# DLRM tower tail: per-slice store-to-load chaining for the pair matrix, a new partition order for pairs and W_top1, and earlier layer-2 and output steps

A Trainium2 kernel in raw Bass, reviewed for correctness before it was run.

## The reference

~~~python
import numpy as np
import jax
import jax.numpy as jnp
def _softmax(x, axis=-1):
    return jax.nn.softmax(x, axis=axis)
def _gelu(x):
    return jax.nn.gelu(x, approximate=True)
def _silu(x):
    return jax.nn.silu(x)
def _sigmoid(x):
    return jax.nn.sigmoid(x)
def _layernorm(x, axis=-1, eps=1e-05):
    m = jnp.mean(x, axis=axis, keepdims=True)
    v = jnp.var(x, axis=axis, keepdims=True)
    return (x - m) / jnp.sqrt(v + eps)
def _scatter_add(tgt, idx, src, axis=0):
    return tgt.at[idx].add(src)
def _segment_sum(src, seg, n):
    return jax.ops.segment_sum(src, seg, n)
kernel_name = 'mk_dlrm_tower_d1_rec_r8_de08eb'
def setup_inputs(seed: int=0):
    np.random.seed(seed)
    _w = jnp.asarray
    def _rec_inputs():
        import jax
        import jax.numpy as jnp
        _tk = jax.random.key(seed)
        dense_ctx = jax.random.normal(jax.random.fold_in(_tk, 190), (512, 16), jnp.float32)
        ids = jnp.stack([jax.random.randint(jax.random.fold_in(_tk, 200 + f), (512,), 0, v, jnp.int32) for f, v in enumerate([1000, 1250, 1250, 125000, 12500, 1000, 12500, 12500, 12500, 12500, 1250, 1000, 1000, 1000, 1250, 12500, 1250, 1250, 1250, 12500, 12500, 1000, 1000, 1000, 1250, 1250, 1000, 1000, 1000, 1250, 1250, 1250])], axis=1)
        tbl_0 = 0.05 * jax.random.normal(jax.random.fold_in(_tk, 500 + 0), (1000, 128), jnp.float32)
        tbl_1 = 0.05 * jax.random.normal(jax.random.fold_in(_tk, 500 + 1), (1250, 128), jnp.float32)
        tbl_2 = 0.05 * jax.random.normal(jax.random.fold_in(_tk, 500 + 2), (1250, 128), jnp.float32)
        tbl_3 = 0.05 * jax.random.normal(jax.random.fold_in(_tk, 500 + 3), (125000, 128), jnp.float32)
        tbl_4 = 0.05 * jax.random.normal(jax.random.fold_in(_tk, 500 + 4), (12500, 128), jnp.float32)
        tbl_5 = 0.05 * jax.random.normal(jax.random.fold_in(_tk, 500 + 5), (1000, 128), jnp.float32)
        tbl_6 = 0.05 * jax.random.normal(jax.random.fold_in(_tk, 500 + 6), (12500, 128), jnp.float32)
        tbl_7 = 0.05 * jax.random.normal(jax.random.fold_in(_tk, 500 + 7), (12500, 128), jnp.float32)
        tbl_8 = 0.05 * jax.random.normal(jax.random.fold_in(_tk, 500 + 8), (12500, 128), jnp.float32)
        tbl_9 = 0.05 * jax.random.normal(jax.random.fold_in(_tk, 500 + 9), (12500, 128), jnp.float32)
        tbl_10 = 0.05 * jax.random.normal(jax.random.fold_in(_tk, 500 + 10), (1250, 128), jnp.float32)
        tbl_11 = 0.05 * jax.random.normal(jax.random.fold_in(_tk, 500 + 11), (1000, 128), jnp.float32)
        tbl_12 = 0.05 * jax.random.normal(jax.random.fold_in(_tk, 500 + 12), (1000, 128), jnp.float32)
        tbl_13 = 0.05 * jax.random.normal(jax.random.fold_in(_tk, 500 + 13), (1000, 128), jnp.float32)
        tbl_14 = 0.05 * jax.random.normal(jax.random.fold_in(_tk, 500 + 14), (1250, 128), jnp.float32)
        tbl_15 = 0.05 * jax.random.normal(jax.random.fold_in(_tk, 500 + 15), (12500, 128), jnp.float32)
        tbl_16 = 0.05 * jax.random.normal(jax.random.fold_in(_tk, 500 + 16), (1250, 128), jnp.float32)
        tbl_17 = 0.05 * jax.random.normal(jax.random.fold_in(_tk, 500 + 17), (1250, 128), jnp.float32)
        tbl_18 = 0.05 * jax.random.normal(jax.random.fold_in(_tk, 500 + 18), (1250, 128), jnp.float32)
        tbl_19 = 0.05 * jax.random.normal(jax.random.fold_in(_tk, 500 + 19), (12500, 128), jnp.float32)
        tbl_20 = 0.05 * jax.random.normal(jax.random.fold_in(_tk, 500 + 20), (12500, 128), jnp.float32)
        tbl_21 = 0.05 * jax.random.normal(jax.random.fold_in(_tk, 500 + 21), (1000, 128), jnp.float32)
        tbl_22 = 0.05 * jax.random.normal(jax.random.fold_in(_tk, 500 + 22), (1000, 128), jnp.float32)
        tbl_23 = 0.05 * jax.random.normal(jax.random.fold_in(_tk, 500 + 23), (1000, 128), jnp.float32)
        tbl_24 = 0.05 * jax.random.normal(jax.random.fold_in(_tk, 500 + 24), (1250, 128), jnp.float32)
        tbl_25 = 0.05 * jax.random.normal(jax.random.fold_in(_tk, 500 + 25), (1250, 128), jnp.float32)
        tbl_26 = 0.05 * jax.random.normal(jax.random.fold_in(_tk, 500 + 26), (1000, 128), jnp.float32)
        tbl_27 = 0.05 * jax.random.normal(jax.random.fold_in(_tk, 500 + 27), (1000, 128), jnp.float32)
        tbl_28 = 0.05 * jax.random.normal(jax.random.fold_in(_tk, 500 + 28), (1000, 128), jnp.float32)
        tbl_29 = 0.05 * jax.random.normal(jax.random.fold_in(_tk, 500 + 29), (1250, 128), jnp.float32)
        tbl_30 = 0.05 * jax.random.normal(jax.random.fold_in(_tk, 500 + 30), (1250, 128), jnp.float32)
        tbl_31 = 0.05 * jax.random.normal(jax.random.fold_in(_tk, 500 + 31), (1250, 128), jnp.float32)
        _rk = jax.random.fold_in(_tk, 7)
        W_top1 = 0.0441942 * jax.random.normal(jax.random.fold_in(_tk, 801), (512, 512), jnp.float32)
        W_top2 = 0.0441942 * jax.random.normal(jax.random.fold_in(_tk, 802), (512, 256), jnp.float32)
        W_top3 = 0.0625 * jax.random.normal(jax.random.fold_in(_tk, 803), (256, 1), jnp.float32)
        b_top1 = jnp.zeros((512,), jnp.float32)
        b_top2 = jnp.zeros((256,), jnp.float32)
        return (dense_ctx, ids, tbl_0, tbl_1, tbl_2, tbl_3, tbl_4, tbl_5, tbl_6, tbl_7, tbl_8, tbl_9, tbl_10, tbl_11, tbl_12, tbl_13, tbl_14, tbl_15, tbl_16, tbl_17, tbl_18, tbl_19, tbl_20, tbl_21, tbl_22, tbl_23, tbl_24, tbl_25, tbl_26, tbl_27, tbl_28, tbl_29, tbl_30, tbl_31, W_top1, b_top1, W_top2, b_top2, W_top3)
    dense_ctx, ids, tbl_0, tbl_1, tbl_2, tbl_3, tbl_4, tbl_5, tbl_6, tbl_7, tbl_8, tbl_9, tbl_10, tbl_11, tbl_12, tbl_13, tbl_14, tbl_15, tbl_16, tbl_17, tbl_18, tbl_19, tbl_20, tbl_21, tbl_22, tbl_23, tbl_24, tbl_25, tbl_26, tbl_27, tbl_28, tbl_29, tbl_30, tbl_31, W_top1, b_top1, W_top2, b_top2, W_top3 = _rec_inputs()
    def _L0_rec_setup():
        import jax, jax.numpy as jnp
        import numpy as np
        N_FEATS = 32
        EMBED_D = 128
        BATCH = 2048
        SELF_INTERACTION = False
        key = jax.random.key(seed)
        x = jax.random.normal(key, (BATCH, N_FEATS, EMBED_D), dtype=jnp.float32)
        return {'x': x}
    _L0_rec_all = _L0_rec_setup()
    _L0_rec_in = {k: v for k, v in _L0_rec_all.items() if k in ()}
    del _L0_rec_all
    return {'dense_ctx': dense_ctx, 'ids': ids, 'tbl_0': tbl_0, 'tbl_1': tbl_1, 'tbl_2': tbl_2, 'tbl_3': tbl_3, 'tbl_4': tbl_4, 'tbl_5': tbl_5, 'tbl_6': tbl_6, 'tbl_7': tbl_7, 'tbl_8': tbl_8, 'tbl_9': tbl_9, 'tbl_10': tbl_10, 'tbl_11': tbl_11, 'tbl_12': tbl_12, 'tbl_13': tbl_13, 'tbl_14': tbl_14, 'tbl_15': tbl_15, 'tbl_16': tbl_16, 'tbl_17': tbl_17, 'tbl_18': tbl_18, 'tbl_19': tbl_19, 'tbl_20': tbl_20, 'tbl_21': tbl_21, 'tbl_22': tbl_22, 'tbl_23': tbl_23, 'tbl_24': tbl_24, 'tbl_25': tbl_25, 'tbl_26': tbl_26, 'tbl_27': tbl_27, 'tbl_28': tbl_28, 'tbl_29': tbl_29, 'tbl_30': tbl_30, 'tbl_31': tbl_31, 'W_top1': W_top1, 'b_top1': b_top1, 'W_top2': W_top2, 'b_top2': b_top2, 'W_top3': W_top3}
def reference(dense_ctx, ids, tbl_0, tbl_1, tbl_2, tbl_3, tbl_4, tbl_5, tbl_6, tbl_7, tbl_8, tbl_9, tbl_10, tbl_11, tbl_12, tbl_13, tbl_14, tbl_15, tbl_16, tbl_17, tbl_18, tbl_19, tbl_20, tbl_21, tbl_22, tbl_23, tbl_24, tbl_25, tbl_26, tbl_27, tbl_28, tbl_29, tbl_30, tbl_31, W_top1, b_top1, W_top2, b_top2, W_top3):
    import jax
    import jax.numpy as jnp
    def _L0_rec_ref(x):
        import jax, jax.numpy as jnp
        import numpy as np
        N_FEATS = 32
        EMBED_D = 128
        BATCH = 2048
        SELF_INTERACTION = False
        B, N, D = x.shape
        dot = jnp.einsum('bnd,bmd->bnm', x, x)
        k = 0 if SELF_INTERACTION else 1
        iu, ju = jnp.triu_indices(N, k=k)
        flat = dot[:, iu, ju]
        return flat
    e = jnp.stack([tbl_0[ids[:, 0]], tbl_1[ids[:, 1]], tbl_2[ids[:, 2]], tbl_3[ids[:, 3]], tbl_4[ids[:, 4]], tbl_5[ids[:, 5]], tbl_6[ids[:, 6]], tbl_7[ids[:, 7]], tbl_8[ids[:, 8]], tbl_9[ids[:, 9]], tbl_10[ids[:, 10]], tbl_11[ids[:, 11]], tbl_12[ids[:, 12]], tbl_13[ids[:, 13]], tbl_14[ids[:, 14]], tbl_15[ids[:, 15]], tbl_16[ids[:, 16]], tbl_17[ids[:, 17]], tbl_18[ids[:, 18]], tbl_19[ids[:, 19]], tbl_20[ids[:, 20]], tbl_21[ids[:, 21]], tbl_22[ids[:, 22]], tbl_23[ids[:, 23]], tbl_24[ids[:, 24]], tbl_25[ids[:, 25]], tbl_26[ids[:, 26]], tbl_27[ids[:, 27]], tbl_28[ids[:, 28]], tbl_29[ids[:, 29]], tbl_30[ids[:, 30]], tbl_31[ids[:, 31]]], axis=1)
    z = _L0_rec_ref(e)
    z = z.reshape(z.shape[0], -1)
    h = jnp.concatenate([z, dense_ctx], axis=1)
    h = jnp.maximum(h @ W_top1 + b_top1, 0.0)
    h = jnp.maximum(h @ W_top2 + b_top2, 0.0)
    y = h @ W_top3
    return y
_drawn_inputs = setup_inputs
def setup_inputs(seed=0):
    import zlib
    import numpy as np
    out = dict(_drawn_inputs(seed))
    spreads = {'b_top1': (0.0, 0.1), 'b_top2': (0.0, 0.1)}
    factors = {}
    for name, (base, spread) in spreads.items():
        noise = np.random.default_rng([zlib.crc32(name.encode()), seed]).standard_normal(out[name].shape)
        drawn = base * np.exp(spread * noise) if base else spread * noise
        out[name] = jnp.asarray(drawn.astype(out[name].dtype))
    for name, factor in factors.items():
        out[name] = (out[name] * factor).astype(out[name].dtype)
    return out
~~~

## The kernel before

This version passed the check below.

~~~python
import concourse.bass as bass
from concourse import mybir
from contextlib import ExitStack
P = 128
B, F, D = 512, 32, 128
ROWS = [1000, 1250, 1250, 125000, 12500, 1000, 12500, 12500, 12500, 12500, 1250, 1000, 1000, 1000,
        1250, 12500, 1250, 1250, 1250, 12500, 12500, 1000, 1000, 1000, 1250, 1250, 1000, 1000,
        1000, 1250, 1250, 1250]
PICK = 14
PICKED = sorted(range(F), key=lambda f: (ROWS[f], f))[:PICK]
GATHERED = [f for f in range(F) if f not in PICKED]
SLOTS = GATHERED + PICKED
GF = len(GATHERED)
KR = [-(-ROWS[f] // P) for f in PICKED]
KRMAX = max(KR)
CHUNK0 = [sum(KR[:t]) for t in range(PICK + 1)]
STEPS = sorted(set(KR))
PIECE = 2
PIECES0 = KR[0] // PIECE
LOW_CUT, HOT_CUT = [4, 4, 2], [3]
def cut(k, sizes):
    at = [0]
    while at[-1] < k:
        at.append(min(k, at[-1] + sizes[min(len(at), len(sizes)) - 1]))
    return list(zip(at[:-1], at[1:]))
LOWS = [cut(KR[0], [PIECE])] + [cut(k, LOW_CUT) for k in KR[1:]]
LOW0 = [sum(len(p) for p in LOWS[:t]) for t in range(PICK + 1)]
BY_ACT = [2, 1, 2, 2, 2, 2, 2, 2, 2, 2, 2, 3, 3, 3]
ALONE = 2
TWOS = -(-PICK // 2)
ACT0 = [sum(BY_ACT[:t]) for t in range(PICK + 1)]
ACT_K0 = [KR[0] - BY_ACT[0]] + [0] * (PICK - 1)
DVE_K0 = [0] + BY_ACT[1:]
GRP, BLK = 64, 128
GROUPS, BLOCKS = B // GRP, B // BLK
TB, SUB = 4, 32
MORE = GF - 4 * TB
BANKS = 1 + BLK // SUB
NB = BLOCKS * BANKS
TILES = [TB if k % BANKS else MORE for k in range(NB)]
TILE0 = [sum(TILES[:k]) for k in range(NB + 1)]
TURNED = PICK - 1
TABLES_HELD, IDS_HELD, HOT, AWAY, ROWS_HELD = 3, 4, 16, 8, 4
CTX = 16
PAIR_K = 16
PC = F * PAIR_K // P
H1, H2 = 512, 256
N1, N2 = H1 // P, H2 // P
PARTS = [(0, 2), (2, 3), (3, 4)]
def build(nc, row_ids, pick_ids, tables, picked, context, w1, w2, small, y):
    f32, f32r, i32, i16 = mybir.dt.float32, mybir.dt.float32r, mybir.dt.int32, mybir.dt.int16
    ALU = mybir.AluOpType
    ACT = mybir.ActivationFunctionType
    ctx = ExitStack()
    with ctx:
        def sb(name, shape, dt):
            return ctx.enter_context(nc.sbuf_tensor(name, shape, dt))
        def pb(name):
            return ctx.enter_context(nc.psum_tensor(name, [P, B], f32))
        def sem(name):
            return ctx.enter_context(nc.semaphore(name))
        ident = sb("ident", [P, P], f32)
        id_sb = sb("id_sb", [P, 2, TILE0[NB]], i32)
        row_no = sb("row_no", [P, TILE0[NB]], i32)
        rows = sb("rows", [P, ROWS_HELD, TB, D], f32)
        emb = sb("emb", [P, B, F], f32)
        own_row_i = sb("own_row_i", [P, len(STEPS), KRMAX], i32)
        own_row = sb("own_row", [P, KR[0]], f32)
        less_row = sb("less_row", [P, len(STEPS), KRMAX], f32)
        pick_id = sb("pick_id", [P, IDS_HELD, B], i16)
        home = sb("home", [P, 2, 2 * F, BLK // 4], f32)
        table = home[:, :, :, :].rearrange("p i c g -> p (i c g)")[:, 0:TABLES_HELD * KRMAX * D].rearrange(
            "p (t n) -> p t n", t=TABLES_HELD)
        high = sb("high", [P, TABLES_HELD, KRMAX * D], f32r)
        low = sb("low", [P, TABLES_HELD, KRMAX * D], f32r)
        onehot = sb("onehot", [P, HOT, B], f32r)
        away = sb("away", [P, AWAY, B], mybir.dt.float16)
        dot_sb = home
        pairs = sb("pairs", [P, BLOCKS, 4, PC, BLK // 4], f32)
        w1_sb = sb("w1_sb", [P, PC, H1], f32)
        w2_sb = sb("w2_sb", [P, N1, H2], f32)
        small_sb = sb("small_sb", [P, N1 + 2 * N2], f32)
        h1 = sb("h1", [P, N1, B], f32)
        h2 = sb("h2", [P, N2, B], f32)
        y_row = sb("y_row", [1, B], f32)
        b1 = small_sb[:, 0:N1]
        b2 = small_sb[:, N1:N1 + N2]
        w3 = small_sb[:, N1 + N2:N1 + 2 * N2]
        turn_ps = [pb(f"turn_ps{i}") for i in range(2)]
        free_ps = [pb(f"free_ps{i}") for i in range(2)]
        two_ps = [ctx.enter_context(nc.psum_tensor(f"two_ps{i}", [P, 2, B], f32)) for i in range(2)]
        pick_ps = [two_ps[(TWOS - 1) % 2][:, i, :] for i in range(2)]
        dot_ps = [free_ps, [two_ps[TWOS % 2][:, i, :] for i in range(2)]]
        own_ps = dot_ps[0][0][:, 0:len(STEPS) * KRMAX].rearrange("p (i k) -> p i k", k=KRMAX)
        h1_ps = [[pick_ps[r % 2][:, BLK * n:BLK * (n + 1)] for n in range(N1)] for r in range(BLOCKS - 1)]
        h1_ps += [[bank[:, 0:BLK] for bank in (turn_ps[0], turn_ps[1], dot_ps[0][1], dot_ps[1][0])]]
        h2_ps = [[dot_ps[0][0][:, 2 * BLK * n:2 * BLK * (n + 1)] for n in range(N2)],
                 [pick_ps[1][:, BLK * n:BLK * (n + 1)] for n in range(N2)],
                 [bank[:, 0:BLK] for bank in (dot_ps[1][1], dot_ps[0][0])]]
        y_ps = [pick_ps[0][0:1, 0:2 * BLK], pick_ps[0][0:1, 2 * BLK:3 * BLK], pick_ps[1][0:1, 0:BLK]]
        last_dot_ps = [dot_ps[1][1], dot_ps[0][1]]
        LAST = BLOCKS - 1
        dot_out = [nc.dram_tensor(f"dot_out{r}", (4, F * (F + 1), BLK // 4), f32).ap() for r in range(BLOCKS)]
        row_ids_in = sem("row_ids_in")
        pick_ids_in = [sem(f"pick_ids_in{t}") for t in range(PICK)]
        piece_in = [sem(f"piece_in{j}") for j in range(PIECES0)]
        table_in = [sem(f"table_in{t}") for t in range(PICK)]
        context_in = sem("context_in")
        weights_in = sem("weights_in")
        rows_in = [sem(f"rows_in{i}") for i in range(ROWS_HELD)]
        stored = sem("stored")
        ident_ready = sem("ident_ready")
        own_rows_made = sem("own_rows_made")
        own_row_ready = sem("own_row_ready")
        less_row_ready = sem("less_row_ready")
        row_no_ready = sem("row_no_ready")
        high_ready = sem("high_ready")
        low_ready = sem("low_ready")
        onehot_dve = sem("onehot_dve")
        away_ready = sem("away_ready")
        onehot_act = sem("onehot_act")
        picked_done = sem("picked_done")
        pick_emb_ready = sem("pick_emb_ready")
        turned = sem("turned")
        emb_ready = sem("emb_ready")
        last_emb_dve = sem("last_emb_dve")
        dots = sem("dots")
        dots_act = sem("dots_act")
        dots_dve = sem("dots_dve")
        dots_stored = [sem(f"dots_stored{r}") for r in range(BLOCKS)]
        pairs_in = [sem(f"pairs_in{r}") for r in range(BLOCKS)]
        h1_done = sem("h1_done")
        h1_act = sem("h1_act")
        h1_dve = sem("h1_dve")
        h2_done = sem("h2_done")
        h2_act = sem("h2_act")
        h2_dve = sem("h2_dve")
        y_done = sem("y_done")
        y_copied = sem("y_copied")
        def width(t):
            return KR[t] * D
        def by_dve(t):
            return CHUNK0[t] - ACT0[t]
        def samples(part):
            r0, r1 = PARTS[part]
            return slice(BLK * r0, BLK * r1)
        def copy_dots(copy, grp, j):
            at = GRP // 4 * (grp % 2) + GRP // 8 * j
            return copy(dot_sb[:, grp // 2 % 2, :, at:at + GRP // 8],
                        dot_ps[grp % 2][j][:, :].rearrange("p (g c) -> p c g", c=2 * F))
        def dots_store(queue, r, s):
            queue.dma_start(dot_out[r][s, 0:F * F, :].rearrange("(a j) g -> a j g", j=F),
                            dot_sb[32 * s:32 * s + 32, r % 2, F * (s % 2):F * (s % 2) + F, :]
                            ).then_inc(dots_stored[r], 16)
        def pairs_load(queue, r, q):
            skewed = dot_out[r].rearrange("s (a x) g -> a s x g", x=F + 1)
            queue.dma_start(pairs[32 * q:32 * q + 32, r, :, :, :].rearrange("a s c g -> a s (c g)"),
                            skewed[:, :, 1 + PC * q:1 + PC * (q + 1), :].rearrange("a s c g -> a s (c g)")
                            ).then_inc(pairs_in[r], 16)
        def copy_last_emb(copy, half):
            out = emb[:, B - SUB:B, 8 * half:8 * half + 8].rearrange("p b (i f) -> p i b f", i=TB // 2)
            return copy(out, turn_ps[(NB - 1 + half) % 2][:, 0:2 * P].rearrange("p (i b f) -> p i b f", i=TB // 2, f=4))
        def copy_last_dots(copy, half):
            at = BLK // 4 - GRP // 8 + GRP // 16 * half
            return copy(dot_sb[:, LAST % 2, :, at:at + GRP // 16],
                        last_dot_ps[half][:, 0:B // 2].rearrange("p (g c) -> p c g", c=2 * F))
        block = ctx.enter_context(nc.Block())
        @block.sync
        def _(sp):
            def ids_load(t):
                if t >= IDS_HELD:
                    sp.wait_ge(onehot_dve, by_dve(t - IDS_HELD + 1))
                    sp.wait_ge(away_ready, ACT0[t - IDS_HELD + 1])
                sp.dma_start(pick_id[:, t % IDS_HELD, :], pick_ids[:, t, :]).then_inc(pick_ids_in[t], 16)
            def table_load(t):
                if t >= TABLES_HELD:
                    sp.wait_ge(low_ready, LOW0[t - TABLES_HELD + 1])
                sp.dma_start(table[:, t % TABLES_HELD, 0:width(t)],
                             picked[P * CHUNK0[t]:P * CHUNK0[t + 1], :].rearrange("(p k) d -> p (k d)", k=KR[t])
                             ).then_inc(table_in[t], 16)
            sp.dma_start(id_sb[:, :, :], row_ids).then_inc(row_ids_in, 16)
            first = picked[0:P * KR[0], :].rearrange("(p k) d -> p (k d)", k=KR[0])
            n = PIECE * D
            for j in range(PIECES0):
                sp.dma_start(table[:, 0, n * j:n * (j + 1)], first[:, n * j:n * (j + 1)]).then_inc(piece_in[j], 16)
            table_load(1)
            for t in range(2, PICK):
                ids_load(t)
                table_load(t)
            for r in range(BLOCKS):
                sp.dma_start(dot_out[r][:, F * F:F * F + CTX, :], context[r]).then_inc(context_in, 16)
            sp.dma_start(small_sb[:, :], small).then_inc(weights_in, 16)
            for c in (0, 2):
                sp.dma_start(w1_sb[:, c:c + 2, :], w1[:, c:c + 2, :]).then_inc(weights_in, 16)
            sp.dma_start(w2_sb[:, :, :], w2.rearrange("(c p) n -> p c n", p=P)).then_inc(weights_in, 16)
            sp.wait_ge(context_in, 16 * BLOCKS)
            def block_out(r):
                sp.wait_ge(dots_act, 2 * r + 2 + (r == LAST))
                sp.wait_ge(dots_dve, 2 * r + 2)
                for s in mine(r):
                    dots_store(sp, r, s)
            def block_in(r):
                sp.wait_ge(dots_stored[r], 64)
                for q in mine(r):
                    pairs_load(sp, r, q)
            def mine(r):
                return range(4 if r == 2 else 2)
            block_out(0)
            block_in(0)
            block_out(1)
            block_in(1)
            block_out(2)
            block_in(2)
            block_out(LAST)
            block_in(LAST)
            sp.wait_ge(y_copied, 2)
            sp.dma_start(y.rearrange("b o -> o b"), y_row[:, :]).then_inc(stored, 16)
            sp.wait_ge(stored, 16)
        @block.gpsimd
        def _(pool):
            for i, k in enumerate(STEPS):
                pool.iota(own_row_i[:, i, 0:k], [[1, k]], base=0, channel_multiplier=k).then_inc(own_rows_made, 1)
            pool.memset(ident[:, :], 0.0).then_inc(ident_ready, 1)
            pool.wait_ge(ident_ready, 1)
            pool.affine_select(out=ident[:, :], in_=ident[:, :], compare_op=ALU.not_equal, fill=1.0,
                               base=0, pattern=[[-1, P]], channel_multiplier=1).then_inc(ident_ready, 1)
            pool.wait_ge(row_no_ready, 1)
            for k in range(NB):
                if k >= ROWS_HELD:
                    pool.wait_ge(turned, k - ROWS_HELD + 1)
                for i in range(TILES[k]):
                    c = TILE0[k] + i
                    pool.indirect_dma_start(
                        rows[:, k % ROWS_HELD, i, :], None, tables,
                        bass.IndirectOffsetOnAxis(ap=row_no[:, c:c + 1], axis=0)
                    ).then_inc(rows_in[k % ROWS_HELD], 16)
        @block.vector
        def _(dve):
            def split_low(t, a, b):
                at = t % TABLES_HELD
                dve.tensor_tensor(low[:, at, a:b], table[:, at, a:b], high[:, at, a:b],
                                  ALU.subtract).then_inc(low_ready, 1)
            def make_onehots(t, k0, k1):
                i, k = STEPS.index(KR[t]), k0
                while t < ALONE and k < k1:
                    dve.tensor_scalar(onehot[:, CHUNK0[t] + k, :], pick_id[:, t, :], own_row[:, k:k + 1], None,
                                      ALU.is_equal).then_inc(onehot_dve, 1)
                    k += 1
                while k < k1:
                    c = CHUNK0[t] + k
                    n = min(k1 - k, HOT - c % HOT)
                    if c + n > HOT:
                        dve.wait_ge(picked_done, c + n - HOT)
                    ids = pick_id[:, t % IDS_HELD, :].unsqueeze(1).broadcast_to([P, n, B])
                    own = own_ps[:, i, k:k + n].unsqueeze(2).broadcast_to([P, n, B])
                    dve.tensor_tensor(onehot[:, c % HOT:c % HOT + n, :], ids, own, ALU.is_equal).then_inc(onehot_dve, n)
                    k += n
            def relu(out, sums, bias, n):
                return dve.tensor_scalar(out, sums, bias[:, n:n + 1], 0.0, ALU.add, ALU.max)
            def dots_out(grp):
                dve.wait_ge(dots, 2 * grp + 2)
                if grp >= 4:
                    dve.wait_ge(dots_stored[grp // 2 - 2], 64)
                copy_dots(dve.tensor_copy, grp, 1).then_inc(dots_dve, 1)
            dve.wait_ge(own_rows_made, len(STEPS))
            for i, k in enumerate(STEPS):
                dve.tensor_copy(own_ps[:, i, 0:k], own_row_i[:, i, 0:k]).then_inc(own_row_ready, 1)
            dve.tensor_copy(own_row[:, :], own_row_i[:, 0, 0:KR[0]]).then_inc(own_row_ready, 1)
            dve.wait_ge(row_ids_in, 16)
            dve.tensor_tensor(row_no[:, :], id_sb[:, 0, :], id_sb[:, 1, :].bitcast(f32), ALU.add).then_inc(row_no_ready, 1)
            dve.wait_ge(own_row_ready, len(STEPS) + 1)
            for i, k in enumerate(STEPS):
                dve.tensor_scalar(less_row[:, i, 0:k], own_ps[:, i, 0:k], -1.0, None, ALU.mult).then_inc(less_row_ready, 1)
            dve.wait_ge(pick_ids_in[0], 16)
            for j in range(PIECES0):
                make_onehots(0, PIECE * j, min(PIECE * (j + 1), KR[0] - BY_ACT[0]))
                dve.wait_ge(high_ready, j + 1)
                split_low(0, PIECE * D * j, PIECE * D * (j + 1))
            for t in range(1, PICK):
                dve.wait_ge(pick_ids_in[t], 16)
                hots = cut(KR[t] - BY_ACT[t], HOT_CUT if t >= ALONE else [3, KR[t]])
                if t < ALONE:
                    make_onehots(t, DVE_K0[t] + hots[0][0], DVE_K0[t] + hots[0][1])
                    hots = hots[1:]
                dve.wait_ge(high_ready, PIECES0 + t)
                if t >= TABLES_HELD:
                    dve.wait_ge(picked_done, CHUNK0[t - TABLES_HELD + 1])
                for i in range(max(len(hots), len(LOWS[t]))):
                    if i < len(LOWS[t]):
                        split_low(t, D * LOWS[t][i][0], D * LOWS[t][i][1])
                    if i < len(hots):
                        make_onehots(t, DVE_K0[t] + hots[i][0], DVE_K0[t] + hots[i][1])
            def relu1(r):
                dve.wait_ge(h1_done, r + 1)
                for n in range(N1):
                    last = relu(h1[:, n, BLK * r:BLK * (r + 1)], h1_ps[r][n], b1, n)
                last.then_inc(h1_dve, 1)
            for grp in range(GROUPS - 2):
                dots_out(grp)
            relu1(0)
            relu1(1)
            dots_out(GROUPS - 2)
            dve.wait_ge(turned, NB)
            copy_last_emb(dve.tensor_copy, 1).then_inc(last_emb_dve, 1)
            dve.wait_ge(dots, 2 * GROUPS)
            copy_last_dots(dve.tensor_copy, 0).then_inc(dots_dve, 1)
            relu1(2)
            for part in (0, 1):
                dve.wait_ge(h2_done, part + 1)
                for n in range(N2):
                    last = relu(h2[:, n, samples(part)], h2_ps[part][n], b2, n)
                last.then_inc(h2_dve, 1)
            for n in (1, 3):
                dve.wait_ge(h1_done, BLOCKS + n)
                relu(h1[:, n, samples(2)], h1_ps[LAST][n], b1, n).then_inc(h1_dve, 1)
            dve.wait_ge(h2_done, 4)
            relu(h2[:, 1, samples(2)], h2_ps[2][1], b2, 1).then_inc(h2_dve, 1)
        @block.scalar
        def _(act):
            def copy(out, in_):
                return act.activation(out, in_, ACT.Copy)
            def relu(out, sums, bias, n):
                return act.activation(out, sums, ACT.Relu, bias=bias[:, n:n + 1])
            def split_high(t):
                act.wait_ge(table_in[t], 16)
                if t >= TABLES_HELD:
                    act.wait_ge(picked_done, CHUNK0[t - TABLES_HELD + 1])
                at = t % TABLES_HELD
                copy(high[:, at, 0:width(t)], table[:, at, 0:width(t)]).then_inc(high_ready, 1)
            def away_from(t, n):
                i, m, k = STEPS.index(KR[t]), ACT0[t] + n, ACT_K0[t] + n
                if m >= AWAY:
                    act.wait_ge(onehot_act, m - AWAY + 1)
                act.activation(away[:, m % AWAY, :], pick_id[:, t % IDS_HELD, :], ACT.Abs,
                               bias=less_row[:, i, k:k + 1]).then_inc(away_ready, 1)
            def make_away(t):
                act.wait_ge(pick_ids_in[t], 16)
                for n in range(BY_ACT[t]):
                    away_from(t, n)
            def make_onehots(t):
                for m in range(ACT0[t], ACT0[t + 1]):
                    c = CHUNK0[t] + ACT_K0[t] - ACT0[t] + m
                    act.wait_ge(away_ready, m + 1)
                    if c >= HOT:
                        act.wait_ge(picked_done, c - HOT + 1)
                    act.activation(onehot[:, c % HOT, :], away[:, m % AWAY, :], ACT.Relu, bias=1.0, scale=-1.0
                                   ).then_inc(onehot_act, 1)
            def pick_out(two):
                t0, t1 = 2 * two, min(2 * two + 2, PICK)
                act.wait_ge(picked_done, CHUNK0[t1])
                copy(emb[:, :, GF + t0:GF + t1],
                     two_ps[two % 2][:, 0:t1 - t0, :].rearrange("p t b -> p b t")).then_inc(pick_emb_ready, 1)
            def emb_out(k):
                act.wait_ge(turned, k + 1)
                r, u = divmod(k, BANKS)
                if u == 0:
                    out = emb[:, BLK * r:BLK * (r + 1), 4 * TB:GF]
                    in_ = turn_ps[k % 2][:, 0:MORE * P].rearrange("p (f b) -> p b f", f=MORE)
                else:
                    b0 = BLK * r + SUB * (u - 1)
                    out = emb[:, b0:b0 + SUB, 0:4 * TB].rearrange("p b (i f) -> p i b f", i=TB)
                    in_ = turn_ps[k % 2][:, :].rearrange("p (i b f) -> p i b f", i=TB, f=4)
                copy(out, in_).then_inc(emb_ready, 1)
            def dots_out(grp):
                act.wait_ge(dots, 2 * grp + 1)
                if grp >= 4:
                    act.wait_ge(dots_stored[grp // 2 - 2], 64)
                copy_dots(copy, grp, 0).then_inc(dots_act, 1)
            for t in range(2):
                act.dma_start(pick_id[:, t, :], pick_ids[:, t, :]).then_inc(pick_ids_in[t], 16)
            for j in range(PIECES0):
                act.wait_ge(piece_in[j], 16)
                n = PIECE * D
                copy(high[:, 0, n * j:n * (j + 1)], table[:, 0, n * j:n * (j + 1)]).then_inc(high_ready, 1)
                if j == 1:
                    act.wait_ge(less_row_ready, len(STEPS))
                    act.wait_ge(pick_ids_in[0], 16)
                if 1 <= j <= BY_ACT[0]:
                    away_from(0, j - 1)
            make_onehots(0)
            split_high(1)
            make_away(1)
            make_onehots(1)
            make_away(2)
            split_high(2)
            for t in range(PICK):
                if t + 2 < PICK:
                    make_onehots(t + 2)
                if t % 2 or t == PICK - 1:
                    pick_out(t // 2)
                if t:
                    emb_out(t - 1)
                if t + 3 < PICK:
                    make_away(t + 3)
                    split_high(t + 3)
            def half_out(r):
                act.wait_ge(dots_act, 2 * r + 2)
                act.wait_ge(dots_dve, 2 * r + 2)
                for s in (2, 3):
                    dots_store(act, r, s)
            def half_in(r):
                act.wait_ge(dots_stored[r], 64)
                for q in (2, 3):
                    pairs_load(act, r, q)
            dots_out(0)
            dots_out(1)
            half_out(0)
            emb_out(TURNED)
            dots_out(2)
            dots_out(3)
            half_in(0)
            for k in range(TURNED + 1, NB - 5):
                emb_out(k)
            half_out(1)
            dots_out(4)
            dots_out(5)
            emb_out(NB - 5)
            emb_out(NB - 4)
            half_in(1)
            dots_out(6)
            emb_out(NB - 3)
            emb_out(NB - 2)
            dots_out(7)
            act.wait_ge(turned, NB)
            copy_last_emb(copy, 0).then_inc(emb_ready, 1)
            act.wait_ge(dots, 2 * GROUPS)
            copy_last_dots(copy, 1).then_inc(dots_act, 1)
            act.wait_ge(dots_dve, GROUPS)
            act.wait_ge(dots_act, GROUPS + 1)
            for s in (2, 3):
                dots_store(act, LAST, s)
            act.wait_ge(dots_stored[LAST], 64)
            for q in (2, 3):
                pairs_load(act, LAST, q)
            for n in (0, 2):
                act.wait_ge(h1_done, BLOCKS + n)
                relu(h1[:, n, samples(2)], h1_ps[LAST][n], b1, n).then_inc(h1_act, 1)
            act.wait_ge(y_done, 1)
            copy(y_row[:, 0:3 * BLK].rearrange("p (r g s) -> p r s g", r=3, s=4),
                 pick_ps[0][0:1, 0:3 * BLK].rearrange("p (r s g) -> p r s g", r=3, s=4)).then_inc(y_copied, 1)
            act.wait_ge(h2_done, 3)
            relu(h2[:, 0, samples(2)], h2_ps[2][0], b2, 0).then_inc(h2_act, 1)
            act.wait_ge(y_done, 2)
            copy(y_row[:, 3 * BLK:B].rearrange("p (g s) -> p s g", s=4),
                 y_ps[2].rearrange("p (s g) -> p s g", s=4)).then_inc(y_copied, 1)
        @block.tensor
        def _(pe):
            def pick(t):
                if t >= 4:
                    pe.wait_ge(pick_emb_ready, t // 2 - 1)
                at, out = t % TABLES_HELD, two_ps[t // 2 % 2][:, t % 2, :]
                for k in range(KR[t]):
                    c = CHUNK0[t] + k
                    for i, (first, _) in enumerate(LOWS[t]):
                        if k == first:
                            pe.wait_ge(low_ready, LOW0[t] + i + 1)
                    if 0 <= k - ACT_K0[t] < BY_ACT[t]:
                        pe.wait_ge(onehot_act, ACT0[t] + k - ACT_K0[t] + 1)
                    else:
                        pe.wait_ge(onehot_dve, by_dve(t) + k - DVE_K0[t] + 1)
                    pe.matmul(out, high[:, at, D * k:D * (k + 1)], onehot[:, c % HOT, :],
                              start=(k == 0), stop=False)
                    pe.matmul(out, low[:, at, D * k:D * (k + 1)], onehot[:, c % HOT, :],
                              start=False, stop=(k == KR[t] - 1)).then_inc(picked_done, 1)
            def turn(k):
                pe.wait_ge(rows_in[k % ROWS_HELD], 16 * sum(TILES[k % ROWS_HELD:k + 1:ROWS_HELD]))
                if k >= 2:
                    pe.wait_ge(emb_ready, k - 1)
                if k == NB - 1:
                    pe.wait_ge(emb_ready, k)
                for i in range(TILES[k]):
                    bank, at = k % 2, i
                    if k == NB - 1:
                        bank, at = (k + i // 2) % 2, i % 2
                    last = pe.transpose(turn_ps[bank][:, at * P:(at + 1) * P], rows[:, k % ROWS_HELD, i, :], ident[:, :])
                last.then_inc(turned, 1)
            def dot(grp, j):
                r, half = divmod(2 * grp + j, BANKS - 1)
                pe.wait_ge(emb_ready, BANKS * r + half + 2)
                if grp >= 2:
                    if j == 0:
                        pe.wait_ge(dots_act, grp - 1)
                    else:
                        pe.wait_ge(dots_dve, grp - 1)
                final = grp == GROUPS - 1 and j == 1
                if final:
                    pe.wait_ge(last_emb_dve, 1)
                    pe.wait_ge(dots_dve, grp)
                for i in range(GRP // 4):
                    g, h = divmod(i, 2)
                    b = GRP * grp + GRP // 2 * j + 2 * i
                    e = emb[:, b:b + 2, :].rearrange("p b f -> p (b f)")
                    bank = dot_ps[grp % 2][j]
                    if final:
                        bank, g = last_dot_ps[g // 4], g % 4
                    out = bank[64 * h:64 * h + 64, 64 * g:64 * g + 64]
                    last = pe.matmul(out, e, e, start=True, stop=True, tile_position=(0, 64 * h))
                last.then_inc(dots, 1)
            def dot_group(grp):
                dot(grp, 0)
                dot(grp, 1)
            def sum1(r, n):
                for c in range(PC):
                    last = pe.matmul(h1_ps[r][n], w1_sb[:, c, n * P:(n + 1) * P], pairs[:, r:r + 1, :, c, :],
                                     start=(c == 0), stop=(c == PC - 1))
                return last
            def layer1(r):
                pe.wait_ge(pairs_in[r], 64)
                for n in range(N1):
                    last = sum1(r, n)
                last.then_inc(h1_done, 1)
            def sum2(part, n, c):
                return pe.matmul(h2_ps[part][n], w2_sb[:, c, n * P:(n + 1) * P], h1[:, c, samples(part)],
                                 start=(c == 0), stop=(c == N1 - 1))
            def sum3(part):
                for c in range(N2):
                    last = pe.matmul(y_ps[part], w3[:, c:c + 1], h2[:, c, samples(part)],
                                     start=(c == 0), stop=(c == N2 - 1))
                return last
            pe.wait_ge(ident_ready, 2)
            for t in range(PICK):
                pick(t)
                if t:
                    turn(t - 1)
            pe.wait_ge(pick_emb_ready, TWOS)
            dot_group(0)
            dot_group(1)
            turn(TURNED)
            dot_group(2)
            dot_group(3)
            for k in range(TURNED + 1, NB - 5):
                turn(k)
            dot_group(4)
            dot_group(5)
            turn(NB - 5)
            turn(NB - 4)
            dot(6, 0)
            pe.wait_ge(weights_in, 64)
            layer1(0)
            layer1(1)
            turn(NB - 3)
            turn(NB - 2)
            dot(6, 1)
            dot(7, 0)
            pe.wait_ge(pairs_in[2], 64)
            pe.wait_ge(h1_dve, 1)
            sum1(2, 0)
            turn(NB - 1)
            sum1(2, 1)
            dot(7, 1)
            sum1(2, 2)
            sum1(2, 3).then_inc(h1_done, 1)
            pe.wait_ge(h1_dve, 2)
            pe.wait_ge(dots_act, GROUPS - 1)
            for n in range(N2):
                for c in range(N1):
                    last = sum2(0, n, c)
            last.then_inc(h2_done, 1)
            pe.wait_ge(h1_dve, 3)
            for n in range(N2):
                for c in range(N1):
                    last = sum2(1, n, c)
            last.then_inc(h2_done, 1)
            pe.wait_ge(pairs_in[LAST], 64)
            pe.wait_ge(emb_ready, NB)
            pe.wait_ge(dots_dve, GROUPS)
            pe.wait_ge(dots_act, GROUPS + 1)
            for n in range(N1):
                sum1(LAST, n).then_inc(h1_done, 1)
            pe.wait_ge(h2_dve, 2)
            sum3(0)
            sum3(1).then_inc(y_done, 1)
            for c in range(N1):
                if c % 2:
                    pe.wait_ge(h1_dve, BLOCKS + c // 2)
                else:
                    pe.wait_ge(h1_act, 1 + c // 2)
                for n in range(N2):
                    last = sum2(2, n, c)
                    if c == N1 - 1:
                        last.then_inc(h2_done, 1)
            pe.wait_ge(h2_act, 1)
            pe.wait_ge(h2_dve, 3)
            sum3(2).then_inc(y_done, 1)
def layout(inputs):
    import numpy as np
    ids = np.asarray(inputs["ids"])
    tbl = [np.asarray(inputs[f"tbl_{f}"]) for f in range(F)]
    start = np.cumsum([0] + [ROWS[f] for f in GATHERED])[:GF].astype(np.float32)
    def by_gather(a):
        tiles = []
        for r in range(BLOCKS):
            of = a[BLK * r:BLK * (r + 1)]
            tiles += [of[:, f] for f in range(4 * TB, GF)]
            tiles += [of[SUB * u:SUB * (u + 1), 4 * i:4 * i + 4].reshape(P) for u in range(BLK // SUB) for i in range(TB)]
        return np.stack(tiles, axis=1)
    starts = by_gather(np.broadcast_to(start, (B, GF)))
    row_ids = np.stack([by_gather(ids[:, GATHERED]), starts.view(ids.dtype)], axis=1)
    order = np.arange(B).reshape(BLOCKS, BLK // 4, 4).transpose(0, 2, 1).reshape(B)
    context = np.asarray(inputs["dense_ctx"])[order].T.reshape(CTX, BLOCKS, 4, BLK // 4).transpose(1, 2, 0, 3)
    w_top1 = np.asarray(inputs["W_top1"])
    place = np.zeros((F, F), np.int64)
    iu, ju = np.triu_indices(F, k=1)
    place[iu, ju] = place[ju, iu] = np.arange(len(iu))
    w1 = np.zeros((F, PAIR_K, H1), w_top1.dtype)
    for a in range(F - 1):
        for k in range(PAIR_K):
            i, j = divmod((F + 1) * a + k + 1, F)
            w1[a, k] = w_top1[place[SLOTS[i], SLOTS[j]]]
    w1[F - 1] = w_top1[len(iu):]
    small = np.concatenate([np.asarray(inputs["b_top1"]).reshape(N1, P).T,
                            np.asarray(inputs["b_top2"]).reshape(N2, P).T,
                            np.asarray(inputs["W_top3"]).reshape(N2, P).T], axis=1)
    return {
        "row_ids": np.ascontiguousarray(row_ids),
        "pick_ids": np.ascontiguousarray(np.broadcast_to(
            np.ascontiguousarray(ids[:, PICKED].T).view(np.int16)[:, ::2], (P, PICK, B))),
        "tables": np.concatenate([tbl[f] for f in GATHERED]),
        "picked": np.concatenate([np.pad(tbl[f], ((0, P * k - ROWS[f]), (0, 0))) for f, k in zip(PICKED, KR)]),
        "context": np.ascontiguousarray(context),
        "w1": np.ascontiguousarray(w1.reshape(F, 4, PC, H1).transpose(1, 0, 2, 3).reshape(P, PC, H1)),
        "w2": np.asarray(inputs["W_top2"]),
        "small": np.ascontiguousarray(small),
    }
def kernel(**inputs):
    import concourse.bacc as bacc
    from concourse.bass_utils import run_bass_kernel_spmd
    nc = bacc.Bacc("TRN2", target_bir_lowering=False, num_devices=1)
    arrays = layout(inputs)
    aps = [nc.dram_tensor(n, a.shape, mybir.dt.from_np(a.dtype), kind="ExternalInput").ap()
           for n, a in arrays.items()]
    y = nc.dram_tensor("y", (B, 1), mybir.dt.float32, kind="ExternalOutput").ap()
    build(nc, *aps, y)
    return run_bass_kernel_spmd(nc, [arrays], core_ids=[0]).results[0]["y"]
~~~

## The change

The change shortens the tail of the kernel. Each quarter of a block's dot products is reloaded as soon as its own store has landed, instead of after all four. The pair rows now sit on partition `4*a + q`, and `w1` is laid out to match.
Layer 2 for the first 256 samples moves forward into the gather and turn phase, with its PSUM bank exchanged with that of part 1. The output row is summed and copied in three pieces split over ScalarE and VectorE, so that less work is left after the last block.

~~~diff
--- before.py
+++ after.py
@@ -93,10 +93,10 @@
         dot_ps = [free_ps, [two_ps[TWOS % 2][:, i, :] for i in range(2)]]
         own_ps = dot_ps[0][0][:, 0:len(STEPS) * KRMAX].rearrange("p (i k) -> p i k", k=KRMAX)
         h1_ps = [[pick_ps[r % 2][:, BLK * n:BLK * (n + 1)] for n in range(N1)] for r in range(BLOCKS - 1)]
         h1_ps += [[bank[:, 0:BLK] for bank in (turn_ps[0], turn_ps[1], dot_ps[0][1], dot_ps[1][0])]]
-        h2_ps = [[dot_ps[0][0][:, 2 * BLK * n:2 * BLK * (n + 1)] for n in range(N2)],
-                 [pick_ps[1][:, BLK * n:BLK * (n + 1)] for n in range(N2)],
+        h2_ps = [[pick_ps[1][:, 2 * BLK * n:2 * BLK * (n + 1)] for n in range(N2)],
+                 [dot_ps[0][0][:, BLK * n:BLK * (n + 1)] for n in range(N2)],
                  [bank[:, 0:BLK] for bank in (dot_ps[1][1], dot_ps[0][0])]]
         y_ps = [pick_ps[0][0:1, 0:2 * BLK], pick_ps[0][0:1, 2 * BLK:3 * BLK], pick_ps[1][0:1, 0:BLK]]
         last_dot_ps = [dot_ps[1][1], dot_ps[0][1]]
         LAST = BLOCKS - 1
@@ -126,9 +126,9 @@
         last_emb_dve = sem("last_emb_dve")
         dots = sem("dots")
         dots_act = sem("dots_act")
         dots_dve = sem("dots_dve")
-        dots_stored = [sem(f"dots_stored{r}") for r in range(BLOCKS)]
+        dots_stored = [[sem(f"dots_stored{r}_{s}") for s in range(4)] for r in range(BLOCKS)]
         pairs_in = [sem(f"pairs_in{r}") for r in range(BLOCKS)]
         h1_done = sem("h1_done")
         h1_act = sem("h1_act")
         h1_dve = sem("h1_dve")
@@ -150,14 +150,18 @@
                         dot_ps[grp % 2][j][:, :].rearrange("p (g c) -> p c g", c=2 * F))
         def dots_store(queue, r, s):
             queue.dma_start(dot_out[r][s, 0:F * F, :].rearrange("(a j) g -> a j g", j=F),
                             dot_sb[32 * s:32 * s + 32, r % 2, F * (s % 2):F * (s % 2) + F, :]
-                            ).then_inc(dots_stored[r], 16)
-        def pairs_load(queue, r, q):
-            skewed = dot_out[r].rearrange("s (a x) g -> a s x g", x=F + 1)
-            queue.dma_start(pairs[32 * q:32 * q + 32, r, :, :, :].rearrange("a s c g -> a s (c g)"),
-                            skewed[:, :, 1 + PC * q:1 + PC * (q + 1), :].rearrange("a s c g -> a s (c g)")
+                            ).then_inc(dots_stored[r][s], 16)
+        def pairs_load(queue, r, s):
+            skewed = dot_out[r][s].rearrange("(a x) g -> a x g", x=F + 1)
+            queue.wait_ge(dots_stored[r][s], 16)
+            queue.dma_start(pairs[:, r, s, :, :].rearrange("p c g -> p (c g)"),
+                            skewed[:, 1:1 + 4 * PC, :].rearrange("a (q c) g -> a q (c g)", q=4)
                             ).then_inc(pairs_in[r], 16)
+        def y_out(copy, r0, r1, sums):
+            return copy(y_row[:, BLK * r0:BLK * r1].rearrange("p (r g s) -> p r s g", r=r1 - r0, s=4),
+                        sums.rearrange("p (r s g) -> p r s g", r=r1 - r0, s=4))
         def copy_last_emb(copy, half):
             out = emb[:, B - SUB:B, 8 * half:8 * half + 8].rearrange("p b (i f) -> p i b f", i=TB // 2)
             return copy(out, turn_ps[(NB - 1 + half) % 2][:, 0:2 * P].rearrange("p (i b f) -> p i b f", i=TB // 2, f=4))
         def copy_last_dots(copy, half):
@@ -199,11 +203,10 @@
                 sp.wait_ge(dots_dve, 2 * r + 2)
                 for s in mine(r):
                     dots_store(sp, r, s)
             def block_in(r):
-                sp.wait_ge(dots_stored[r], 64)
-                for q in mine(r):
-                    pairs_load(sp, r, q)
+                for s in mine(r):
+                    pairs_load(sp, r, s)
             def mine(r):
                 return range(4 if r == 2 else 2)
             block_out(0)
             block_in(0)
@@ -212,9 +215,9 @@
             block_out(2)
             block_in(2)
             block_out(LAST)
             block_in(LAST)
-            sp.wait_ge(y_copied, 2)
+            sp.wait_ge(y_copied, 3)
             sp.dma_start(y.rearrange("b o -> o b"), y_row[:, :]).then_inc(stored, 16)
             sp.wait_ge(stored, 16)
         @block.gpsimd
         def _(pool):
@@ -259,9 +262,9 @@
                 return dve.tensor_scalar(out, sums, bias[:, n:n + 1], 0.0, ALU.add, ALU.max)
             def dots_out(grp):
                 dve.wait_ge(dots, 2 * grp + 2)
                 if grp >= 4:
-                    dve.wait_ge(dots_stored[grp // 2 - 2], 64)
+                    dve.wait_ge(pairs_in[grp // 2 - 2], 64)
                 copy_dots(dve.tensor_copy, grp, 1).then_inc(dots_dve, 1)
             dve.wait_ge(own_rows_made, len(STEPS))
             for i, k in enumerate(STEPS):
                 dve.tensor_copy(own_ps[:, i, 0:k], own_row_i[:, i, 0:k]).then_inc(own_row_ready, 1)
@@ -294,28 +297,32 @@
                 dve.wait_ge(h1_done, r + 1)
                 for n in range(N1):
                     last = relu(h1[:, n, BLK * r:BLK * (r + 1)], h1_ps[r][n], b1, n)
                 last.then_inc(h1_dve, 1)
+            def relu2(part):
+                dve.wait_ge(h2_done, part + 1)
+                for n in range(N2):
+                    last = relu(h2[:, n, samples(part)], h2_ps[part][n], b2, n)
+                last.then_inc(h2_dve, 1)
             for grp in range(GROUPS - 2):
                 dots_out(grp)
             relu1(0)
             relu1(1)
+            relu2(0)
             dots_out(GROUPS - 2)
             dve.wait_ge(turned, NB)
             copy_last_emb(dve.tensor_copy, 1).then_inc(last_emb_dve, 1)
             dve.wait_ge(dots, 2 * GROUPS)
             copy_last_dots(dve.tensor_copy, 0).then_inc(dots_dve, 1)
             relu1(2)
-            for part in (0, 1):
-                dve.wait_ge(h2_done, part + 1)
-                for n in range(N2):
-                    last = relu(h2[:, n, samples(part)], h2_ps[part][n], b2, n)
-                last.then_inc(h2_dve, 1)
+            relu2(1)
             for n in (1, 3):
                 dve.wait_ge(h1_done, BLOCKS + n)
                 relu(h1[:, n, samples(2)], h1_ps[LAST][n], b1, n).then_inc(h1_dve, 1)
             dve.wait_ge(h2_done, 4)
             relu(h2[:, 1, samples(2)], h2_ps[2][1], b2, 1).then_inc(h2_dve, 1)
+            dve.wait_ge(y_done, 2)
+            y_out(dve.tensor_copy, 2, 3, y_ps[1]).then_inc(y_copied, 1)
         @block.scalar
         def _(act):
             def copy(out, in_):
                 return act.activation(out, in_, ACT.Copy)
@@ -363,9 +370,9 @@
                 copy(out, in_).then_inc(emb_ready, 1)
             def dots_out(grp):
                 act.wait_ge(dots, 2 * grp + 1)
                 if grp >= 4:
-                    act.wait_ge(dots_stored[grp // 2 - 2], 64)
+                    act.wait_ge(pairs_in[grp // 2 - 2], 64)
                 copy_dots(copy, grp, 0).then_inc(dots_act, 1)
             for t in range(2):
                 act.dma_start(pick_id[:, t, :], pick_ids[:, t, :]).then_inc(pick_ids_in[t], 16)
             for j in range(PIECES0):
@@ -398,11 +405,11 @@
                 act.wait_ge(dots_dve, 2 * r + 2)
                 for s in (2, 3):
                     dots_store(act, r, s)
             def half_in(r):
-                act.wait_ge(dots_stored[r], 64)
-                for q in (2, 3):
-                    pairs_load(act, r, q)
+                act.wait_ge(context_in, 16 * BLOCKS)
+                for s in (2, 3):
+                    pairs_load(act, r, s)
             dots_out(0)
             dots_out(1)
             half_out(0)
             emb_out(TURNED)
@@ -428,22 +435,19 @@
             act.wait_ge(dots_dve, GROUPS)
             act.wait_ge(dots_act, GROUPS + 1)
             for s in (2, 3):
                 dots_store(act, LAST, s)
-            act.wait_ge(dots_stored[LAST], 64)
-            for q in (2, 3):
-                pairs_load(act, LAST, q)
+            for s in (2, 3):
+                pairs_load(act, LAST, s)
+            act.wait_ge(y_done, 1)
+            y_out(copy, 0, 2, y_ps[0]).then_inc(y_copied, 1)
             for n in (0, 2):
                 act.wait_ge(h1_done, BLOCKS + n)
                 relu(h1[:, n, samples(2)], h1_ps[LAST][n], b1, n).then_inc(h1_act, 1)
-            act.wait_ge(y_done, 1)
-            copy(y_row[:, 0:3 * BLK].rearrange("p (r g s) -> p r s g", r=3, s=4),
-                 pick_ps[0][0:1, 0:3 * BLK].rearrange("p (r s g) -> p r s g", r=3, s=4)).then_inc(y_copied, 1)
             act.wait_ge(h2_done, 3)
             relu(h2[:, 0, samples(2)], h2_ps[2][0], b2, 0).then_inc(h2_act, 1)
-            act.wait_ge(y_done, 2)
-            copy(y_row[:, 3 * BLK:B].rearrange("p (g s) -> p s g", s=4),
-                 y_ps[2].rearrange("p (s g) -> p s g", s=4)).then_inc(y_copied, 1)
+            act.wait_ge(y_done, 3)
+            y_out(copy, 3, 4, y_ps[2]).then_inc(y_copied, 1)
         @block.tensor
         def _(pe):
             def pick(t):
                 if t >= 4:
@@ -511,8 +515,13 @@
                 last.then_inc(h1_done, 1)
             def sum2(part, n, c):
                 return pe.matmul(h2_ps[part][n], w2_sb[:, c, n * P:(n + 1) * P], h1[:, c, samples(part)],
                                  start=(c == 0), stop=(c == N1 - 1))
+            def layer2(part):
+                for n in range(N2):
+                    for c in range(N1):
+                        last = sum2(part, n, c)
+                last.then_inc(h2_done, 1)
             def sum3(part):
                 for c in range(N2):
                     last = pe.matmul(y_ps[part], w3[:, c:c + 1], h2[:, c, samples(part)],
                                      start=(c == 0), stop=(c == N2 - 1))
@@ -538,39 +547,32 @@
             pe.wait_ge(weights_in, 64)
             layer1(0)
             layer1(1)
             turn(NB - 3)
+            pe.wait_ge(h1_dve, 2)
+            layer2(0)
             turn(NB - 2)
             dot(6, 1)
             dot(7, 0)
             pe.wait_ge(pairs_in[2], 64)
-            pe.wait_ge(h1_dve, 1)
             sum1(2, 0)
             turn(NB - 1)
             sum1(2, 1)
             dot(7, 1)
             sum1(2, 2)
             sum1(2, 3).then_inc(h1_done, 1)
-            pe.wait_ge(h1_dve, 2)
+            pe.wait_ge(h1_dve, 3)
+            pe.wait_ge(h2_dve, 1)
+            sum3(0).then_inc(y_done, 1)
             pe.wait_ge(dots_act, GROUPS - 1)
-            for n in range(N2):
-                for c in range(N1):
-                    last = sum2(0, n, c)
-            last.then_inc(h2_done, 1)
-            pe.wait_ge(h1_dve, 3)
-            for n in range(N2):
-                for c in range(N1):
-                    last = sum2(1, n, c)
-            last.then_inc(h2_done, 1)
+            layer2(1)
             pe.wait_ge(pairs_in[LAST], 64)
             pe.wait_ge(emb_ready, NB)
             pe.wait_ge(dots_dve, GROUPS)
             pe.wait_ge(dots_act, GROUPS + 1)
             for n in range(N1):
                 sum1(LAST, n).then_inc(h1_done, 1)
             pe.wait_ge(h2_dve, 2)
-            sum3(0)
-            sum3(1).then_inc(y_done, 1)
             for c in range(N1):
                 if c % 2:
                     pe.wait_ge(h1_dve, BLOCKS + c // 2)
                 else:
@@ -578,8 +580,10 @@
                 for n in range(N2):
                     last = sum2(2, n, c)
                     if c == N1 - 1:
                         last.then_inc(h2_done, 1)
+            pe.wait_ge(y_copied, 1)
+            sum3(1).then_inc(y_done, 1)
             pe.wait_ge(h2_act, 1)
             pe.wait_ge(h2_dve, 3)
             sum3(2).then_inc(y_done, 1)
 def layout(inputs):
@@ -617,9 +621,9 @@
             np.ascontiguousarray(ids[:, PICKED].T).view(np.int16)[:, ::2], (P, PICK, B))),
         "tables": np.concatenate([tbl[f] for f in GATHERED]),
         "picked": np.concatenate([np.pad(tbl[f], ((0, P * k - ROWS[f]), (0, 0))) for f, k in zip(PICKED, KR)]),
         "context": np.ascontiguousarray(context),
-        "w1": np.ascontiguousarray(w1.reshape(F, 4, PC, H1).transpose(1, 0, 2, 3).reshape(P, PC, H1)),
+        "w1": np.ascontiguousarray(w1.reshape(P, PC, H1)),
         "w2": np.asarray(inputs["W_top2"]),
         "small": np.ascontiguousarray(small),
     }
 def kernel(**inputs):
~~~

## The check

The check is the build for the chip, then a run in the instruction-level simulator with its race detector on. The run must end, and the outputs must be finite and agree with the reference within bounds. The ways it can end:

A. it passes
B. a data race: two accesses to the same memory (SBUF, PSUM or DRAM) that nothing orders, a PSUM bank conflict among them
C. a semaphore race: a wait that different increments can meet, or an increment or clear that is not ordered with a wait and can change what the wait sees
D. deadlock or hang: instructions wait on each other for ever, whether the build finds the cycle, the simulator stops, or the run times out
E. NaN or inf turns up in an output or on the way
F. wrong values: finite, but they differ from the reference by more than the check allows
G. a read of memory that was never written or still holds another tile's data, or an access out of bounds
H. the build refuses the kernel: no space, an operand or instruction that the hardware rules do not allow, or a check of the builder such as low-precision accumulation
I. the chip stops the program with an error

## The review, before the run

**Pair layout.** `pairs_load` reads rows `33a+1+4q+c` of `dot_out[r][s]` into partition `4a+q`, chunk `c`. `w1.reshape(P, PC, H1)` sends `w1[a, 4q+c]` to `[4a+q, c]`, so the two agree. The highest row read is 31·33+16 = 1039. Stores fill rows 0..1023 and the context fills 1024..1039, so nothing unwritten is read.

**DMA shape (least trusted).** The destination is `[128, 128]` and the source is `[32, 4, 128]`. Both hold 16384 elements in the same order with 512-byte runs. Every other `dma_start` here has equal shapes, so a strict builder check would refuse this one. Dim 0 of the SBUF side remains the partition. The Trainium skill's "DMA: Bandwidth & Descriptors" describes the engine count as a divisor of both sides' slowest dims (32 and 128 give 16), which suggests that the sides may differ.

**Store to load.** Each `dots_stored[r][s]` gets one increment of 16, and the same queue waits for it. SP handles s=0,1 (all four for r=2); ACT handles 2,3 for r=0,1,3. `pairs_in[r]` therefore reaches 64 for every r. ACT no longer inherits SP's context wait, and `act.wait_ge(context_in, 16 * BLOCKS)` in `half_in` replaces it. The LAST loads come later on ACT.

**`dot_sb` reuse.** `dots_out(4..7)` wait on `pairs_in[grp // 2 - 2]`. Every load followed its own store, so 64 means that all four reads of `dot_sb` are over. ACT issues `half_in(0)` before `dots_out(4)` and `half_in(1)` before `dots_out(6)`, so it does not wait on itself.

**PSUM banks.**
- `pick_ps[1]`: `layer2(0)` follows `h1_dve` 2, so `relu1(1)` has read it. `sum3(2)` follows `h2_dve` 3, past `relu2(0)`.
- `pick_ps[0]`: `sum1(2,0)` also follows `h1_dve` 2, so removing the wait for 1 is harmless. `sum3(0)` follows `h1_dve` 3.
- `sum3(1)` shares that bank with ACT's read of `y_ps[0]`. `pe.wait_ge(y_copied, 1)` separates them. DVE's read of `y_ps[1]` needs `y_done` 2, hence comes after ACT's read.
- `dot_ps[0][0]`: `layer2(1)` follows `dots_act` 7, the copy of group 6. `sum2(2,1,·)` follows `h2_dve` 2, so `relu2(1)` has read it.
- `dot_ps[1][1]` is free at `dots_dve` 8. The LAST layer-1 banks keep their `emb_ready`, `dots_dve` and `dots_act` waits.

The Trainium skill's "PSUM — Partial Sum Buffer" says a starting matmul clears written-bits over the whole bank in its quadrants. No two open groups share a bank here: each `sum1` and `sum2` group closes before the next starts in its bank, and the interleaved part-2 sums use separate banks.

**Counts.** `h2_done` goes 1, 2, 3, 4; `h2_dve` 1, 2, 3; `h1_dve` 3 then 4, 5; `h1_act` 1, 2; `y_done` 1, 2, 3; `y_copied` 3. Only ACT's first copy can meet PE's `y_copied` 1, because DVE's increment and ACT's second both come after that wait. About 86 semaphores are used, below the 256 on the core, of which some are reserved.

**Deadlock.** PE's early `h1_dve` 2 wait needs DVE's `relu1(0)` and `relu1(1)`, which precede `dots_out(6)`. DVE's `relu2(0)` needs `layer2(0)`, which PE reaches after `turn(17)`, needing only ACT's `emb_out(15)` and the gathers. `dot(6,1)` needs `dots_dve` 5, already given. The final dot needs `dots_dve` 7 and `last_emb_dve`, and DVE reaches both. ACT issues its LAST loads before waiting on `y_done` 1; PE signals that before waiting on `pairs_in[LAST]`. No cycle found.

**Outputs.** The three `y_out` ranges cover 0:256, 256:384 and 384:512, with the same (s, g) to (g, s) permutation as before. The arithmetic is otherwise unchanged apart from contraction order.

Chances: A 77%, B 4%, C 2%, D 3%, E 0.5%, F 3%, G 1%, H 9%, I 0.5%.
Forecast: A

## The result

The version passed the check. It also gave the right result on a Trainium2 chip.

## An earlier try

An earlier version of this change failed with a data race:

~~~text
RaceCondition: Single-core race (core 0)
READ(dot_out0) without proper synchronization with prior op WRITE(dot_out0) that updates context_in to 16, but this READ only waited on context_in >= 0. Both are SDMA packets (numbered per (queue, engine) ring, over the whole run, in the order their producers registered them): prior is packets on HWDGE queue of SP (qSPDynamicHW) engines 0,1,2,3 (#30 on engine 0); current is packets on HWDGE queue of Activation (qActDynamicHW) engines 0,1,2,3 (#4 on engine 0): different DMA queues, and nothing but a waited semaphore orders packets across queues. Remedy: wait the earlier DMA's semaphore before i [cut]
Prior Instruction I-113 :  SP DMACopy out=[dt.float32@dot_out0_set+32768:[[33792, 4], [1, 512]]] in=[dt.float32@context_set:[[512, 4], [1, 512]]] queue=qSPDynamicHW mode=Copy oob_is_err=True cce_op=AluOpType.bypass single_packet=False ant_dge_precooked=False  update:S[context_in]+=16
[cut]
~~~

From that version to this one:

~~~diff
--- before.py
+++ after.py
@@ -156,7 +156,7 @@
             skewed = dot_out[r][s].rearrange("(a x) g -> a x g", x=F + 1)
             queue.wait_ge(dots_stored[r][s], 16)
             queue.dma_start(pairs[:, r, s, :, :].rearrange("p c g -> p (c g)"),
-                            skewed[:, 1:1 + 4 * PC, :].rearrange("a (q c) g -> q a (c g)", q=4)
+                            skewed[:, 1:1 + 4 * PC, :].rearrange("a (q c) g -> a q (c g)", q=4)
                             ).then_inc(pairs_in[r], 16)
         def y_out(copy, r0, r1, sums):
             return copy(y_row[:, BLK * r0:BLK * r1].rearrange("p (r g s) -> p r s g", r=r1 - r0, s=4),
@@ -406,6 +406,7 @@
                 for s in (2, 3):
                     dots_store(act, r, s)
             def half_in(r):
+                act.wait_ge(context_in, 16 * BLOCKS)
                 for s in (2, 3):
                     pairs_load(act, r, s)
             dots_out(0)
@@ -621,7 +622,7 @@
         "tables": np.concatenate([tbl[f] for f in GATHERED]),
         "picked": np.concatenate([np.pad(tbl[f], ((0, P * k - ROWS[f]), (0, 0))) for f, k in zip(PICKED, KR)]),
         "context": np.ascontiguousarray(context),
-        "w1": np.ascontiguousarray(w1.reshape(F, 4, PC, H1).transpose(1, 0, 2, 3).reshape(P, PC, H1)),
+        "w1": np.ascontiguousarray(w1.reshape(P, PC, H1)),
         "w2": np.asarray(inputs["W_top2"]),
         "small": np.ascontiguousarray(small),
     }
~~~

## Which parts matter

Each of these was run through the same check:

- the change without its part at lines 553 to 621 (from `pe.wait_ge(h1_dve, 2)`) of the kernel before: failed with a data race ("PsumBankConflict: PSUM bank conflict (core 0): DVE READ(free_ps0) and the earlier PE WRITE(free_ps0) both use PSUM bank 2, partitions 0-31, and nothing orders them: the earlier instruction is PE instruction #629 and engine DVE is only synchronized with PE instructions through #628. Two engines may not access one 2048-byte PSUM bank within the same 32-partition quadrant at the same time, reads included and whether or not their bytes overlap (here partitions 0-127 on PE and 0-127 on DVE): the bank is one single-ported RAM per partition and the hardware doe")

## Why

**Context rows in `dot_out`.** A pair load reads rows 1024..1039 of each slice, which hold the context. SP writes them with DMAs that count `context_in`.

In the kernel before, ACT waited for `dots_stored[r]` to reach 64. Two of those four stores come from SP, after `sp.wait_ge(context_in, 16 * BLOCKS)`, so ACT got the context order through them. With one semaphore per slice, ACT waits only for its own stores (s = 2, 3), and that order is gone. The earlier try failed there: its message says the read "only waited on context_in >= 0".

This version adds `act.wait_ge(context_in, 16 * BLOCKS)` to `half_in`. 64 covers all four blocks, so ACT's loads for the last block are covered too. SP keeps its own wait. Of the three parts changed since that try, only this one adds order.

**Layout.** The other two parts go together. The load order "q a" with the old `w1` became "a q" with `w1.reshape(P, PC, H1)`, so `w1[a, 4q+c]` and its pair row both sit at `[4a+q, c]`. Changing one alone would multiply pairs by the wrong weights (not run). The message puts the old ACT load on engines 0,1,2,3, which fits an outer source dimension of 4. By the Trainium skill's "DMA: Bandwidth & Descriptors", outer sizes 32 and 128 allow 16 engines.

**Layer 2 of part 0.** It now runs after `turn(NB - 3)`, when group 6's dots in `dot_ps[0][0]` may not yet have been copied by ACT. Its sums therefore moved to `pick_ps[1]`, which `pe.wait_ge(h1_dve, 2)` shows free. With the old banks, and no wait for that copy, it could overwrite those dots too early (not run). `layer2(1)` may use `dot_ps[0][0]` after `pe.wait_ge(dots_act, GROUPS - 1)`.

The run with lines 553 to 621 left out kept the early `layer2(0)` and restored the old tail, which does part 0 again. `h2_done` then reaches 2 with the second run of part 0, before part 1 is finished. DVE's `relu2(1)` waits for 2 and may read `free_ps0` while PE writes part 1 there. The reported conflict fits that reading exactly. In this version part 0 runs once, so 2 means that part 1 is finished. That run also restored the old `w1`, but stopped first, so it says nothing of the layout.

**`dot_sb` reuse.** Groups 4 to 7 wait for `pairs_in[grp // 2 - 2]` at 64. Each of the four loads was issued after its own store had landed, so all four reads of `dot_sb` are over. A wait for 32 would not prove that all four stores had landed (not run).

**Output sums.** `y_ps[0]` and `y_ps[1]` share `pick_ps[0]`. `pe.wait_ge(h1_dve, 3)` puts `sum3(0)` after `relu1(2)` has read that bank. `pe.wait_ge(y_copied, 1)` puts `sum3(1)` after ACT's copy. Only that copy can supply the 1: DVE's needs `y_done` 2 and ACT's second needs 3, and PE gives both later. PE's waits for `h1_act` just before it give the same order, since ACT makes this copy before the two steps that count `h1_act`; the wait for `y_copied` states that order directly.

**No cycle.** ACT waits for `y_done` 1 after issuing its last loads, and PE signals it before waiting for `pairs_in[LAST]`.

No run takes out one of these waits alone; the earlier try, which lacked the context wait, failed on the order that this wait gives. The rest is read from the code and agrees with the pass.

## On a chip

The version also gave the right result on a Trainium2 chip, so the simulator pass left nothing open for that run. Other timings rest on the order that the code gives; no further chip runs are shown.

## The review in hindsight

The forecast A was right. The deciding step was: "ACT no longer inherits SP's context wait, and `act.wait_ge(context_in, 16 * BLOCKS)` in `half_in` replaces it." That is the order whose absence made the earlier try fail, and the review saw that ACT had inherited it from SP.

The `y_copied` step was sound as well: it named the shared bank, and it showed that no other increment can meet PE's wait for 1.

The largest doubt, 9% on H for a `[128, 128]` destination against a `[32, 4, 128]` source, proved harmless. This version built with those shapes. The earlier try, with a three-dimensional source against the same destination, also got past the build to the race detector.

The review checked that the new bank of `layer2(0)` is free. It did not say why the banks were exchanged, namely that group 6's dots in `dot_ps[0][0]` may not yet be copied at that point. This did not affect the verdict.

## What to carry to other kernels

When one shared DMA semaphore is split into one per slice, list what each waiter got from the increments it no longer waits for. Another queue's store may have carried that queue's earlier waits with it, and where no other wait still gives that order, it must then be written out, as the earlier try shows. When a stage moves earlier, remove it from its old place and recount its semaphore: with the stage done twice, a later wait could be met too soon, and the check reported a PSUM bank conflict.
